# A change to a kernel

A Trainium2 kernel in raw Bass. Each change is traced through the code before it is run; then its result is given, and at the end why.

## The inputs

The reference program's inputs, by name, type and shape:

~~~text
x: float32 [4, 512, 512]
fside_BxSxS_0: float32 [4, 512, 512]
cond_512: float32 [4, 128]
L0_cond_w: float32 [512]
L0_cond_u: float32 [512]
L0_attn_Wq: float32 [512, 512]
L0_attn_Wk: float32 [512, 512]
L0_attn_Wv: float32 [512, 512]
L0_attn_Wg: float32 [512, 512]
L0_attn_Wo: float32 [512, 512]
L0_attn_gamma: float32 [512]
L0_attn_beta: float32 [512]
L0_cond2_w: float32 [512]
L0_cond2_u: float32 [512]
L0_ffn_gate_weight: float32 [16, 512]
L0_ffn_e_score_correction_bias: float32 [16]
L0_ffn_gate_proj: float32 [16, 352, 512]
L0_ffn_up_proj: float32 [16, 352, 512]
L0_ffn_down_proj: float32 [16, 512, 352]
L0_ffn_shared_gate_w: float32 [704, 512]
L0_ffn_shared_up_w: float32 [704, 512]
L0_ffn_shared_down_w: float32 [512, 704]
L1_cond_w: float32 [512]
L1_cond_u: float32 [512]
L1_attn_W_in: float32 [2192, 512]
L1_attn_W_theta: float32 [32, 512]
L1_attn_W_lambda: float32 [16, 512]
L1_attn_W_out: float32 [512, 1024]
L1_attn_B_bias: float32 [1, 64]
L1_attn_C_bias: float32 [1, 64]
L1_attn_A_log: float32 [16]
L1_attn_D_param: float32 [16]
L1_attn_dt_bias: float32 [16]
L1_cond2_w: float32 [512]
L1_cond2_u: float32 [512]
L1_ffn_gate_w: float32 [2048, 512]
L1_ffn_up_w: float32 [2048, 512]
L1_ffn_down_w: float32 [512, 2048]
~~~

## The kernel

This version passes the check below. Parts that the changes do not touch are left out, as marked.

~~~python
from contextlib import ExitStack
import concourse.bass as bass
from concourse import mybir
import numpy as np
F32 = mybir.dt.float32
F32R = mybir.dt.float32r
BF16 = mybir.dt.bfloat16
U32 = mybir.dt.uint32
ALU = mybir.AluOpType
ACT = mybir.ActivationFunctionType
AX = mybir.AxisListType
P = 128
NB, T, D = 4, 512, 512
NC = D // P
NT = T // P
LAYERS = 4
# ... lines 17 to 19 left out
NE, EI, NSH = 16, 352, 2
# ... lines 21 to 42 left out
    def __init__(self, sem, per, unit=1, before=0):
        self.sem, self.per, self.unit, self.before = sem, per, unit, before
    def at(self, b, k):
        return (b * self.per + k + self.before) * self.unit
# ... lines 47 to 59 left out
        row, at, size = np.arange(P), np.arange(P // 2), 1 << i
# ... lines 61 to 85 left out
    at, n = {}, 0
    for k, v in parts.items():
        at[k] = (n, v.shape[1])
# ... lines 89 to 101 left out
def build(nc, A, out, scratch_fq, scratch_mx):
# ... lines 103 to 113 left out
    with ctx:
# ... lines 115 to 118 left out
        def series(name, steps, once=False):
            sem = ctx.enter_context(nc.semaphore(name))
            return [Event(sem, 0 if once else steps, 1, i) for i in range(steps)]
# ... lines 122 to 134 left out
        R = [sb(f"ratio{i}", NC * T) for i in range(LAYERS)]
# ... lines 136 to 151 left out
        gwT = carve(NC * NE)
# ... lines 153 to 175 left out
        tile_tab = comb.bitcast(U), gwT.bitcast(U)
# ... lines 177 to 191 left out
        setup_pe, wo_beta = series("setup_pe", 2, once=True)
        setup_act, wo_scaled = series("setup_act", 2, once=True)
        N1 = 2 * NB * NC
        NPAIR = N1 + NB * NC
        ld_f = [ev(f"ld_f{i}", 1, 16) for i in range(2)]
        r_half, r_scan, r_done = series("r_dve", 3)
        r_ek, r_eu, r_eu2 = series("r_act", 3)
        st_r = [ev(f"st_r{i}", 1, 32) for i in range(2)]
        sig0 = ev("sig0", NC)
        h0_ready = ev("h0_ready", 2)
        x1a = ev("x1a", NC)
        sig1 = ev("sig1", NC)
        x1b = ev("x1b", NC)
        x2_ready = ev("x2_ready", NT)
        sig2 = ev("sig2", NT)
        h2_ready = ev("h2_ready", NT)
        x3_ready = ev("x3_ready", NT)
        sig3 = ev("sig3", NT)
        h_tile = ev("h_tile", NT)
        x4_ready = ev("x4_ready", NC)
        stored = ev("stored", 1, 16)
        prep_ld = [ev(f"prep_ld{i}", 0, 16) for i in range(4)]
        prep_s = ev("prep_s", 0)
        prep_a = ev("prep_a", 0)
        prep_q = ev("prep_q", 0)
        prep_t = ev("prep_t", 0)
        prep_c = ev("prep_c", 0)
        prep_st = [ev(f"prep_st{i}", 0, 16) for i in range(2)]
        NU = NB * NC
        ld_gw = ev("ld_gw", 4, 16)
        g_proj = ev("g_proj", 4)
        g_evac = ev("g_evac", 4)
        g_pool = ev("g_pool", 2)
        g_qe = ev("g_qe", 1)
        g_s = ev("g_s", NL)
        g_upd = ev("g_upd", NL)
        g_mrg = ev("g_mrg", NLM)
        g_rect = ev("g_rect", NL - NLM)
        g_kt = ev("g_kt", 1)
        g_ktm = ev("g_ktm", 1)
        g_kv = ev("g_kv", 1)
        g_sbd = ev("g_sbd", 1)
        g_d = ev("g_d", 1)
        g_dv = ev("g_dv", 1)
        g_y = ev("g_y", 1)
        y_evac = ev("y_evac", 1)
# ... lines 238 to 244 stand in the diff
        m_ht = ev("m_ht", NT)
        m_hrow = ev("m_hrow", NT)
        st_h = [ev(f"st_h{i}", NT // 2, 16) for i in range(2)]
        m_gate = ev("m_gate", ST)
        m_up = ev("m_up", ST)
        m_silu = ev("m_silu", ST)
        m_prod = ev("m_prod", ST)
        m_down = ev("m_down", ST)
        ids_zero = ev("ids_zero", 0, 16)
        ids_put = [ev(f"ids_put{i}", NTK, 16) for i in range(2)]
        relaid = ev("relaid", 0, 16)
        e_tab, e_phys, *e_pad = series("e_tab", 5, once=True)
        ld_ix = [ev(f"ld_ix{i}", 1, 16) for i in range(4)]
        ld_eg = [ev(f"ld_eg{i}", 1, 16) for i in range(3)]
        ld_ed = [ev(f"ld_ed{i}", 1, 32) for i in range(3)]
        e_rows = [ev(f"e_rows{i}", 1, 32) for i in range(2)]
        e_x = ev("e_x", 2)
        e_xt = ev("e_xt", 2)
        e_gate = ev("e_gate", 1)
        e_silu = ev("e_silu", 2)
        e_up = ev("e_up", 2)
        e_int = ev("e_int", 1)
        e_row = ev("e_row", 1)
        e_rowt = ev("e_rowt", 1)
        e_down = ev("e_down", 2)
        e_y = ev("e_y", 2)
        st_y = [ev(f"st_y{i}", 1, 16) for i in range(2)]
        NYG = 6
        y_rows = [ev(f"y_rows{i}", 1, 16) for i in range(NYG)]
        y_acc = ev("y_acc", NB * NTK)
        y_sum = ev("y_sum", NT)
        y_tr = ev("y_tr", NT)
        ld_xb = ev("ld_xb", 1, 16)
        ld_r2 = ev("ld_r2", 1, 16)
        ld_r3 = ev("ld_r3", 1, 16)
        ld_sm = ev("ld_sm", 1, 16)
        ld_sw = ev("ld_sw", 4, 16)
        ld_so = ev("ld_so", 2, 16)
        s_proj, s_ms, s_dtavg, s_perm, s_tm, s_cb = series("s_set_pe", 6)
        s_raw, s_sq, s_th, s_ln, s_rms, s_ea, s_sin, s_exps = series("s_set_act", 8)
        s_v, s_dt, s_cs, s_ang, s_bcn, s_rope, s_tmc, s_cst = series("s_set_dve", 8)
        s_xz = ev("s_xz", NT * 4)
        s_silu = ev("s_silu", NT * 4)
# ... lines 288 to 294 left out
        s_yo = ev("s_yo", NT)
        s_st = ev("s_st", NT - 1)
        s_state = ev("s_state", NT - 1)
        s_gx = ev("s_gx", NT)
        s_dx = ev("s_dx", NT)
        s_xdec = ev("s_xdec", NT - 1)
        s_sdec = ev("s_sdec", NT - 1)
        s_y = ev("s_y", NT)
        s_yss = ev("s_yss", NT)
        s_yr = ev("s_yr", NT)
        s_yn = ev("s_yn", NT)
        s_tr = ev("s_tr", NT)
        s_ynT = ev("s_ynT", NT)
        s_out = ev("s_out", NT)
        ld_fw = [ev(f"ld_fw{s}", 2, 16) for s in range(2)]
        f_tx = ev("f_tx", NT)
        f_vx = ev("f_vx", NT)
        f_qx = ev("f_qx", NT)
        f_tq = ev("f_tq", NT)
        f_xT = ev("f_xT", NT)
        f_gate = ev("f_gate", NT * FB)
        f_mul = ev("f_mul", NT * FB)
        f_gu = ev("f_gu", NT * FB)
        f_silu = ev("f_silu", NT * FB)
        f_q = ev("f_q", NT * FB)
        f_tr = ev("f_tr", NT * FB)
        f_hT = ev("f_hT", NT * FB)
        f_down = ev("f_down", FB - 1 + NC)
        def ch(ap, c):
            return ap[:, c * T:(c + 1) * T]
        def r3(ap, n):
            return ap.rearrange("p (a n) -> p a n", n=n)
        def tile_of(x, k):
            return x[:, 0:NC * T].rearrange("p (c t) -> p c t", c=NC)[:, :, k * P:(k + 1) * P]
        gw = w(0, 4 * NC * P).rearrange("p (m c o) -> p m c o", m=4, c=NC)
        qS, kS, aS = [[w(a + i * T, T) for i in range(2)] for a in (2048, 3072, 4096)]
        qa, tots = w(5120, T), w(5632, T)
        tot, at = [], 0
        for i in range(1, NL + 1):
            tot.append(tots[:, at:at + (T >> i)])
            at += T >> i
        qe = [gla[:, i * 2048:(i + 1) * 2048] for i in range(2)]
        qk, dv, qc = gla[:, 4096:4608], gla[:, 4608:5120], gla[:, 5120:5504]
        Am = [w(6144, 2048), big[:, 0:2048]]
# ... lines 339 to 348 stand in the diff
        X1 = [xT[:, :], w(14848, NC * T)]
        rk = w(3584, 3 * 1024)
        hrow = [w(6656 + s * 512, 512) for s in range(2)]
        shw = [big[:, 2048 + j * (GUW + DW):2048 + (j + 1) * (GUW + DW)] for j in range(ST)]
        sgt = [small2[:, s * T:(s + 1) * T] for s in range(2)]
        inter = [small2[:, (2 + s) * T:(3 + s) * T] for s in range(2)]
        zeros = inter[1][:, 0:NE * CAP // P]
        ekp, eup = (R[2][:, i * 1024:(i + 1) * 1024] for i in range(2))
# ... lines 357 to 363 stand in the diff
        def halves_to(j):
            return sum(half_tile(i) for i in range(j))
        def table_at(j):
            return NWH + halves_to(j) if half_tile(j) else j - halves_to(j)
        def slots_of(j):
            n = table_at(j)
            a = n * SLOTS if n < NWH else NWH * SLOTS + (n - NWH) * HALF
            return slice(a, a + (HALF if half_tile(j) else SLOTS))
        def subs(j):
            return range(1 if half_tile(j) else 2)
        def rows_at(j):
            return 16 * sum(len(subs(i)) for i in range(j % 2, j + 1, 2))
        egu = [w(a, 2 * NC * EC * P).rearrange("p (a o) -> p a o", o=EC * P) for a in (10240, 0, 3584)]
        edn = [w(a, EC * D) for a in (13312, 6656, 8192)]
        hg = [r3(big[:, a:a + 2 * D], D) for a in (768, 9408)]
        yo = [w(14848 + s * 1024, 1024) for s in range(2)]
        xt = [r3(xT[:, s * 1024:(s + 1) * 1024], SLOTS) for s in range(2)]
        einter = [hT[:, s * 768:(s + 1) * 768] for s in range(2)]
        esg = big[:, 0:768]
        def erow(j):
            return einter[j % 2][:, EC * P:EC * P + EI]
        NIN, NQV = 4, 3
        PQ = 2048
        pin = [big[:, PQ + s * 512:PQ + (s + 1) * 512] for s in range(NIN)]
        pq = [big[:, PQ + 2048 + s * 512:PQ + 2560 + s * 512] for s in range(2)]
        pt_ = [big[:, PQ + 3072 + s * 512:PQ + 3584 + s * 512] for s in range(2)]
        pv = [big[:, PQ + 4096 + s * 512:PQ + 4608 + s * 512] for s in range(NQV)]
        pm = [big[:, PQ + 5632 + s * 512:PQ + 6144 + s * 512] for s in range(NQV)]
        pamx = [big[:, PQ + 7168 + s * 64:PQ + 7232 + s * 64] for s in range(NQV)]
        NFQ, NMX = 26, 48
        NPREP = NFQ + NMX
        X2 = [R[0], xT]
        xb = R[1]
        yg = [w(s * 512, 512) for s in range(4)] + [w(14144, 512), small2[:, 2048:2560]]
        yacc = [w(13120 + s * 512, 512) for s in range(2)]
        wzx = big[:, 0:8192].rearrange("p (m c o) -> p m c o", m=4, c=NC)
        wout = big[:, 8192:12288].rearrange("p (m c o) -> p m c o", m=2, c=4)
        wm6 = w(14912, 1024).rearrange("p (c o) -> p c o", c=NC)
        ynT = w(0, 8 * T)
        ynT8 = ynT.rearrange("p (i t) -> p i t", i=8)
        xh = [w(4096 + k * 1024, 1024) for k in range(NT)]
        o = 8192
        Xd = w(o, 1024)
        CB = (6, 5, 4, 6)
# ... lines 408 to 462 left out
        def _(sp):
            for dst, src in ((const[:, :], A["consts"]), (condT, A["condT"]),
                             (wu, A["wu"]), (gwT, A["gwT"]),
# ... lines 466 to 493 left out
            sp.dma_start(r3(X1[0], T), A["xT"][0]).then_inc(ld_x.sem, 16)
# ... lines 495 to 503 left out
            def store_r(m):
                b, _, c = unit_of(m)
                sp.wait_ge(r_done.sem, r_done.at(m, 1))
                for g in range(2):
                    sp.dma_start(d_r[b, g][:, c, :], ch(R[g], c)).then_inc(st_r[m % 2].sem, 16)
# ... lines 509 to 550 left out
            for b in range(NB):
                if b + 1 < NB:
                    if b:
                        sp.wait_ge(st_x1.sem, st_x1.at(b - 1, 1))
                    sp.dma_start(r3(X1[(b + 1) % 2], T), A["xT"][b + 1]).then_inc(ld_x.sem, 16)
# ... lines 556 to 573 left out
                sp.dma_start(d_x[b], r3(X1[b % 2], T)).then_inc(st_x1.sem, 16)
# ... lines 575 to 605 left out
            def load_batch(b):
                sp.dma_start(r3(xb[:, :], T), d_x[b]).then_inc(ld_xb.sem, 16)
                sp.dma_start(r3(R[2][:, :], T), d_r[b, 0]).then_inc(ld_r2.sem, 16)
            def load_r3(b):
                sp.dma_start(r3(R[3][:, :], T), d_r[b, 1]).then_inc(ld_r3.sem, 16)
# ... lines 611 to 639 left out
            for oc in range(NC):
                sp.wait_ge(x4_ready.sem, x4_ready.at(NB - 1, oc + 1))
                sp.dma_start(out[NB - 1][:, oc, :], ch(X2[(NB - 1) % 2], oc)).then_inc(stored.sem, 16)
            sp.wait_ge(stored.sem, 16 * (NB - 1 + NC))
        @block.tensor
        def _(pe):
# ... lines 646 to 648 left out
            def project(u, i):
# ... lines 650 to 657 left out
                for n in range(NT if m == 2 else 1):
                    for k in range(NC):
                        if m == 2:
                            mm = pe.matmul(dst[:, n * P:(n + 1) * P], ch(hT, k)[:, n * P:(n + 1) * P], gw[:, m, k, :],
                                           start=(k == 0), stop=(k == NC - 1))
                        else:
                            mm = pe.matmul(dst, gw[:, m, k, :], ch(hT, k), start=(k == 0), stop=(k == NC - 1))
# ... lines 665 to 717 left out
                    pe.matmul(bank(6)[:, k * P:(k + 1) * P], dv[:, k * P:(k + 1) * P], idn, start=False, stop=False)
                pe.wait_ge(g_sbd.sem, g_sbd.at(u, 1))
                for k in range(NT - 1):
                    mm = pe.matmul(bank(6)[:, (k + 1) * P:(k + 2) * P], Sbd[:, k * P:(k + 1) * P],
                                   qc[:, k * P:(k + 1) * P], start=False, stop=(k == NT - 2))
                mm.then_inc(g_y.sem, 1)
            def chunk(b, c):
                u = b * NC + c
                for i in range(NL):
                    scores(u, i)
                    if i == 0 and c:
                        key_transposes(u - 1)
                    if i == 1 and c:
                        states(u - 1)
                    if i < 3 and c < NC - 1:
                        project(u + 1, i)
                    if i == 3:
                        same_step(u)
                    if i in (3, 4) and c:
                        values(u - 1, range(2 * i - 6, 2 * i - 4))
                    if i == 4 and c:
                        values_end(u - 1)
                    if i == 5 and c < NC - 1:
                        project(u + 1, 3)
                    if b == 0 and c == NC - 1 and i < NC:
                        if i == 0:
                            pe.wait_ge(ld_wo.sem, 32)
                            pe.wait_ge(g_evac.sem, g_evac.at(u, 4))
                        for k in range(NC):
                            mm = pe.matmul(bank(1)[:, i:i + 1], wo[:, k, i * P:(i + 1) * P],
                                           gb[:, NC + k:NC + k + 1], start=(k == 0), stop=(k == NC - 1))
                        if i == NC - 1:
                            mm.then_inc(wo_beta.sem, 1)
                if c == NC - 1:
                    pe.wait_ge(y_evac.sem, y_evac.at(u - 1, 1))
                    for k in range(NC - 1):
                        pe.matmul(bank(0), cst("avg_d"), ch(yT, k), start=(k == 0), stop=False)
                    key_transposes(u)
                    values(u, range(NT))
                    states(u)
                    values_end(u)
            def attention_out(b):
                pe.wait_ge(y_evac.sem, y_evac.at(b * NC + NC - 1, 1))
# ... lines 761 to 784 stand in the diff
                        pe.wait_ge(m_hrow.sem, m_hrow.at(b, t - 1))
                    for c in range(NC):
                        mm = pe.transpose(bank(4 + t % 2)[:, c * P:(c + 1) * P], ch(h1, c)[:, t * P:(t + 1) * P], idn)
                    mm.then_inc(m_ht.sem, 1)
                def shared_down(j):
                    pe.wait_ge(m_prod.sem, m_prod.at(b, j + 1))
                    for oc in range(NC):
                        mm = pe.matmul(bank(oc), shw[j][:, GUW + oc * P:GUW + (oc + 1) * P], inter[j % 2],
                                       start=(j == 0), stop=(j == ST - 1))
                    mm.then_inc(m_down.sem, 1)
                if b == 0:
                    pe.wait_ge(ld_shared.sem, 16 * ST)
                pe.wait_ge(m_hrow.sem, m_hrow.at(b, NT))
                for j in range(ST):
                    for which, event, free in ((0, m_gate, m_silu), (1, m_up, m_prod)):
                        if j:
                            pe.wait_ge(free.sem, free.at(b, j))
                        for k in range(NC):
                            a = (which * NC + k) * P
                            mm = pe.matmul(bank(4 + which), shw[j][:, a:a + P], ch(h1, k),
                                           start=(k == 0), stop=(k == NC - 1))
                        mm.then_inc(event.sem, 1)
                    if j == (0 if b == NB - 1 else 1):
                        pe.wait_ge(m_mask.sem, m_mask.at(b, 1))
                        pe.matmul(bank(7)[:, 64:128], cst("tri"), rk[:, 448:512], start=True, stop=True)
                        pe.matmul(bank(7)[:, 128:192], cst("ones"), rk[:, 448:512], start=True, stop=True)\
                          .then_inc(m_pref.sem, 1)
                    if j:
                        shared_down(j - 1)
                shared_down(ST - 1)
            for b in range(NB):
                pe.wait_ge(h0_ready.sem, h0_ready.at(b, 1))
                pe.wait_ge(ld_gw.sem, ld_gw.at(b * NC, 4))
                if b:
                    pe.wait_ge(m_slot.sem, m_slot.at(b - 1, 1))
                    pe.wait_ge(m_prod.sem, m_prod.at(b - 1, ST))
                for k in range(NC):
                    if k == NC - 1:
                        pe.wait_ge(h0_ready.sem, h0_ready.at(b, 2))
                    for m in PIECES[:2]:
                        mm = pe.matmul(bank(PB0[m]), gw[:, m, k, :], ch(hT, k), start=(k == 0), stop=(k == NC - 1))
                        if k == NC - 1:
                            mm.then_inc(g_proj.sem, 1)
                for i in range(2, 4):
# ... lines 829 to 886 left out
            pe.wait_ge(m_slot.sem, m_slot.at(NB - 1, 1))
# ... lines 888 to 930 left out
            for b in range(NB):
# ... lines 932 to 935 left out
                for i, (a, n) in enumerate(((0, 64), (64, 64), (128, 128))):
                    if b:
                        pe.wait_ge(x4_ready.sem, x4_ready.at(b - 1, i + 1))
                    for k in range(NC):
                        mm = pe.matmul(bank(i, n), wm6[:, k, a:a + n], ch(hT, k), start=(k == 0), stop=(k == NC - 1))
# ... lines 941 to 944 left out
                for i in range(NT * 4):
# ... lines 946 to 977 left out
                    for kk in range(NC):
                        mm = pe.matmul(bank(6 + i % 2), ch(hT, kk)[:, k * P:(k + 1) * P], wzx[:, m, kk, :],
# ... lines 980 to 983 left out
                def x_transpose(t, dst=7):
# ... lines 985 to 989 left out
                    for c in range(NC):
                        mm = pe.transpose(bank(dst)[:, c * P:(c + 1) * P], ch(hT, c)[:, t * P:(t + 1) * P], idn)
# ... lines 992 to 1019 left out
                def out_project(k, half):
# ... lines 1021 to 1026 left out
                    for oc in range(2 * half, 2 * half + 2):
                        for i in range(8):
                            mm = pe.matmul(bank(7)[:, oc * P:(oc + 1) * P], wout[:, i // 4, i % 4, oc * P:(oc + 1) * P],
# ... lines 1030 to 1093 left out
                def f_downs(ib, a=0, e=NT):
                    pe.wait_ge(f_hT.sem, f_hT.at(b, ib * NT + e))
                    t = slice(a * P, e * P)
                    for oc in range(NC):
                        for i in range(4):
                            mm = pe.matmul(bank(oc)[:, t], fw[ib % 2][:, 2, i, oc * P:(oc + 1) * P], hqT[ib % 2][:, i, t],
                                           start=(ib == 0 and i == 0), stop=(ib == FB - 1 and i == 3 and e == NT))
                        if e == NT and (ib == FB - 1 or oc == NC - 1):
# ... lines 1102 to 1151 left out
        def _(act):
            act.wait_ge(setup_pe.sem, setup_pe.at(0, 1))
            act.activation(tf, bank(0)[:, 0:NB], ACT.Sigmoid)
# ... lines 1155 to 1159 left out
            def sigmoids0(b):
# ... lines 1161 to 1163 left out
                for c in range(NC):
                    act.activation(ch(hT, c), ch(X1[b % 2], c), ACT.Sigmoid).then_inc(sig0.sem, 1)
# ... lines 1166 to 1171 left out
            def evacuate(u, i):
# ... lines 1173 to 1178 left out
                if m == 3:
                    q = act.activation(dst, src, ACT.Sigmoid)
# ... lines 1181 to 1210 left out
            def y_out(u):
                act.wait_ge(g_y.sem, g_y.at(u, 1))
                act.activation(ch(yT, u % NC), bank(6), ACT.Copy).then_inc(y_evac.sem, 1)
            for b in range(NB):
                for i in range(3):
                    evacuate(b * NC, i)
                spread(b * NC)
                evacuate(b * NC, 3)
                exps(2 * NC * b + NC + 1)
                for c in range(NC):
                    u = b * NC + c
                    if c:
                        carry_over(u - 1)
                    if c + 1 < NC:
                        for i in range(3):
                            evacuate(u + 1, i)
                        if c == 1:
                            exps(2 * NC * b + NC + 2)
                    elif b == 0:
                        act.wait_ge(wo_beta.sem, wo_beta.at(0, 1))
                        act.activation(wob, bank(1)[:, 0:NC], ACT.Copy)
                        for k in range(NC):
                            q = act.activation(wo[:, k, :], wo[:, k, :], ACT.Copy, scale=gb[:, k:k + 1])
                        q.then_inc(wo_scaled.sem, 1)
                    if c == NC - 1:
                        exps(2 * NC * b + NC + 3)
                    rectangles(u, 4)
                    if c:
                        y_out(u - 1)
                    if c + 1 < NC:
                        spread(u + 1)
                    rectangles(u, 5)
                    if c + 1 < NC:
                        evacuate(u + 1, 3)
                    rectangles(u, 6)
                carry_over(b * NC + NC - 1)
                y_out(b * NC + NC - 1)
                for c in range(NC):
                    act.wait_ge(ln_cent.sem, ln_cent.at(b, c + 1))
                    act.activation(ch(ysq, c), ch(yT, c), ACT.Square).then_inc(ln_sq.sem, 1)
                act.wait_ge(ln_var.sem, ln_var.at(b, 1))
                act.activation(sdv, bank(6), ACT.Sqrt, bias=eps_ln).then_inc(ln_sd.sem, 1)
                if b + 1 < NB:
# ... lines 1254 to 1260 stand in the diff
                    act.wait_ge(m_ht.sem, m_ht.at(b, t + 1))
                    if b or t >= 2:
                        act.wait_ge(st_h[t % 2].sem, st_h[t % 2].at(b, t // 2))
                    act.activation(hrow[t % 2], bank(4 + t % 2), ACT.Copy).then_inc(m_hrow.sem, 1)
                if b + 1 < NB:
                    sigmoids0(b + 1)
                for j in range(ST):
                    act.wait_ge(m_gate.sem, m_gate.at(b, j + 1))
                    if j >= 2:
                        act.wait_ge(m_prod.sem, m_prod.at(b, j - 1))
                    act.activation(sgt[j % 2], bank(4), ACT.Silu).then_inc(m_silu.sem, 1)
                    if j in SHARED_EXPS and b + 1 < NB:
                        exps(2 * NC * (b + 1) + SHARED_EXPS[j])
            def scale_groups(i):
                act.wait_ge(prep_s.sem, i + 1)
                if i < NFQ:
                    for g in range(4):
                        q = act.activation(pv[i % NQV][:, g * P:(g + 1) * P], pin[i % NIN][:, g * P:(g + 1) * P],
                                           ACT.Copy, scale=pamx[i % NQV][:, g:g + 1])
                    act.drain()
                    q = act.activation(pv[i % NQV], pv[i % NQV], ACT.Copy, bias=MAGIC)
                else:
                    q = act.activation(pm[i % NQV], pv[i % NQV], ACT.Copy, scale=2.0 ** 20)
                q.then_inc(prep_a.sem, 1)
            def expert_xt(j):
                for s in subs(j):
                    act.wait_ge(e_x.sem, e_x.at(j, s + 1))
                    if j >= 2:
                        act.wait_ge(e_up.sem, e_up.at(j - 2, 2))
                    act.activation(xt[j % 2][:, :, s * P:(s + 1) * P], r3(bank(2 + s), P), ACT.Copy)\
                       .then_inc(e_xt.sem, 2 // len(subs(j)))
            def expert_y(j):
                for s in subs(j):
                    act.wait_ge(e_down.sem, e_down.at(j, s + 1))
                    if j >= 2:
                        act.wait_ge(st_y[j % 2].sem, 16 * (j // 2))
                    else:
                        act.wait_ge(st_x1.sem, st_x1.at(NB - 1, 1))
                    act.activation(yo[j % 2][:, s * D:(s + 1) * D], bank(s), ACT.Copy)\
                       .then_inc(e_y.sem, 2 // len(subs(j)))
            def prep_out(i):
                act.wait_ge(prep_t.sem, i + 1)
                if i >= 2:
# ... lines 1304 to 1335 left out
            def sigmoid2(b, k):
                act.wait_ge(x2_ready.sem, x2_ready.at(b, k + 1))
                act.activation(tile_of(hT, k), tile_of(X2[b % 2], k), ACT.Sigmoid).then_inc(sig2.sem, 1)
            for k in range(NT):
                sigmoid2(0, k)
            for b in range(NB):
# ... lines 1342 to 1347 left out
                act.activation(lamt, bank(2)[96:96 + SH, :], ACT.Sigmoid).then_inc(s_th.sem, 1)
# ... lines 1349 to 1385 left out
                def sigmoid3(k):
                    act.wait_ge(x3_ready.sem, x3_ready.at(b, k + 1))
                    act.activation(tile_of(hT, k), tile_of(X2[b % 2], k), ACT.Sigmoid).then_inc(sig3.sem, 1)
# ... lines 1389 to 1434 left out
        def _(pool):
# ... lines 1436 to 1440 left out
            for b in range(NB):
# ... lines 1442 to 1457 left out
                pool.wait_ge(m_slot.sem, m_slot.at(b, 1))
# ... lines 1459 to 1509 left out
        def _(dve):
# ... lines 1511 to 1552 left out
            def quotient(g, c):
                return stt(out=ch(R[g], c), in0=nb2[:, 0:T], scalar=1e8, in1=eup[:, 0:T], op0=ALU.min, op1=ALU.mult)
# ... lines 1555 to 1587 left out
            def gate0(b, columns):
                for c in columns:
                    dve.wait_ge(sig0.sem, sig0.at(b, c + 1))
                    q = tt(ch(hT, c), ch(hT, c), ch(R[0], c), ALU.mult)
                    if c >= NC - 2:
                        q.then_inc(h0_ready.sem, 1)
            def ratio_piece(n):
                m, piece = divmod(n, 6)
                b, g, c = unit_of(m)
                dk = decay3[:, b, g * NC + c:g * NC + c + 1]
                def forward(a):
                    half = slice(a * T, (a + 1) * T)
                    dve.tensor_tensor_scan(nf2[:, half], dk.to_broadcast([P, T]), ekp[:, half], 0.0,
                                           ALU.mult, ALU.add)
                def backward(a):
                    half = slice(a * T, (a + 1) * T)
                    return dve.tensor_tensor_scan(nb2[:, half][:, ::-1], dk.to_broadcast([P, T]),
                                                  ekp[:, half][:, ::-1], 0.0, ALU.mult, ALU.add)
                if piece == 0:
                    dve.wait_ge(r_ek.sem, r_ek.at(m, 1))
                    bounded_products(ekp, m)
                    dve.drain()
                    forward(0)
                elif piece == 1:
                    backward(0)
                    forward(1)
                elif piece == 2:
                    backward(1).then_inc(r_scan.sem, 2)
                    dve.wait_ge(r_eu.sem, r_eu.at(m, 1))
                    bounded_products(eup, m)
                elif piece == 3:
                    nf, nb = r3(nf2, T)[:, :, 0:T - 1], r3(nb2, T)[:, :, 1:T]
                    stt(out=nf, in0=nb, scalar=dk, in1=nf, op0=ALU.mult, op1=ALU.add)
                    dve.drain()
                    tt(eup, eup, nf2, ALU.add)
                elif piece == 4:
                    dve.reciprocal(nb2[:, 0:T], eup[:, T:2 * T])
                else:
                    quotient(g, c).then_inc(r_done.sem, 1)
                dve.drain()
            for n in range(6 * NC):
                ratio_piece(n)
            gate0(0, range(NC))
            def attention(b):
# ... lines 1632 to 1650 left out
                            .to_broadcast([P, 8, P // 2 // size, size])
                        for half in range(2):
                            q = dve.copy_predicated(dst[:, 8 * half:8 * half + 8, :, 1, :], mask,
                                                    bank(first + half).rearrange("p (g n l) -> p g n l", g=8, l=size))
                        q.then_inc(g_mrg.sem, 1)
                    dve.drain()
                def block_states(u):
                    dve.wait_ge(g_kv.sem, g_kv.at(u, 1))
                    own = cst("own_head").unsqueeze(1).to_broadcast([P, NT - 1, P])
                    q = tt(r3(Sbd, P), r3(bank(7)[:, 0:3 * P], P), own, ALU.mult)
                    for k in range(1, NT - 1):
                        dve.drain()
                        a, e = Sbd[:, (k - 1) * P:k * P], Sbd[:, k * P:(k + 1) * P]
                        q = stt(out=e, in0=a, scalar=tot[NL - 1][:, k:k + 1], in1=e, op0=ALU.mult, op1=ALU.add)
                    q.then_inc(g_sbd.sem, 1)
                    dve.drain()
                def same_step(u):
                    dve.wait_ge(g_d.sem, g_d.at(u, 1))
                    dve.wait_ge(g_evac.sem, g_evac.at(u, 4))
                    if u:
                        dve.wait_ge(g_y.sem, g_y.at(u - 1, 1))
                    tt(r3(dv, GK), r3(Vt[u % 2], GK), bcast(bank(7)[:, 384:400], GK), ALU.mult).then_inc(g_dv.sem, 1)
                r0 = 6 * (2 * NC * b + NC)
                for n in range(6):
                    ratio_piece(r0 + n)
                for c in range(NC):
                    u = b * NC + c
                    for i in range(NL):
                        level(u, i)
                        if i == 2 and c:
                            block_states(u - 1)
                        if i == 5:
                            same_step(u)
                        if i in LEVEL_PIECES[c]:
                            ratio_piece(r0 + LEVEL_PIECES[c][i])
                ratio_piece(r0 + 20)
                block_states(b * NC + NC - 1)
                ratio_piece(r0 + 21)
                dve.wait_ge(ln_mean.sem, ln_mean.at(b, 1))
                for c in range(NC):
                    tt(ch(yT, c), ch(yT, c), bank(0), ALU.subtract).then_inc(ln_cent.sem, 1)
                for n in (22, 23):
                    ratio_piece(r0 + n)
# ... lines 1694 to 1702 stand in the diff
                    tt(ch(ysq, oc), bank(OB[oc]), sdv, ALU.mult)
# ... lines 1704 to 1716 stand in the diff
                sfc, pr, grp, gcm, grk = rk[:, 64:128], rk[:, 128:224], rk[:, 224:240], rk[:, 240:304], rk[:, 304:320]
                gcm2, rnk, wsum, mask = rk[:, 320:384], rk[:, 384:448], rk[:, 512:520], rk[:, 448:512]
                cmp, cmp2 = rk[:, 1024:2048], rk[:, 2048:3072]
                dve.wait_ge(m_score.sem, m_score.at(b, 1))
                tt(r3(sfc, NE), r3(sc, NE), gate_bias.unsqueeze(1).to_broadcast([P, NT, NE]), ALU.add)
                dve.drain()
                s4, p6 = r3(sfc, 4), r3(pr, 6)
                tt(p6[:, :, 0:3], s4[:, :, 0:3], s4[:, :, 1:4], ALU.add)
                tt(p6[:, :, 3:5], s4[:, :, 0:2], s4[:, :, 2:4], ALU.add)
                tt(p6[:, :, 5:6], s4[:, :, 0:1], s4[:, :, 3:4], ALU.add)
                dve.drain()
                dve.tensor_reduce(grp, p6, AX.X, ALU.max)
                dve.drain()
                def ranks(val, n, c1, c2, low, rank):
                    v3 = r3(val, n)
                    others = v3.unsqueeze(2).to_broadcast([P, NT, n, n])
                    own = v3.unsqueeze(3).to_broadcast([P, NT, n, n])
                    f4 = [x.rearrange("p (t i j) -> p t i j", t=NT, i=n) for x in (c1, c2)]
                    lw = low.rearrange("p (i j) -> p i j", i=n).unsqueeze(1).to_broadcast([P, NT, n, n])
                    tt(f4[0], others, own, ALU.is_gt)
                    tt(f4[1], others, own, ALU.is_ge)
                    dve.drain()
                    tt(f4[1], f4[1], lw, ALU.mult)
                    dve.drain()
                    tt(c1, c1, c2, ALU.max)
                    dve.drain()
                    dve.tensor_reduce(rank, r3(c1, n), AX.X, ALU.add)
                    dve.drain()
                ranks(grp, 4, gcm, gcm2, cst("low4"), grk)
                ts(grk, grk, 1.5, None, ALU.is_lt)
                dve.drain()
                tt(r3(sfc, 4), r3(sfc, 4), bcast(grk, 4), ALU.mult)
                dve.drain()
                ranks(sfc, NE, cmp, cmp2, cst("low16"), rnk)
                ts(mask, rnk, TOPK - 0.5, None, ALU.is_lt).then_inc(m_mask.sem, 1)
                dve.drain()
                tt(sc, sc, mask, ALU.mult)
                dve.drain()
                dve.tensor_reduce(wsum[:, 0:4], r3(sc, NE), AX.X, ALU.add)
                dve.drain()
                ts(wsum[:, 0:4], wsum[:, 0:4], 1e-20, None, ALU.add)
                dve.drain()
                dve.reciprocal(wsum[:, 4:8], wsum[:, 0:4])
# ... lines 1760 to 1767 left out
            def picks(b):
                sc, cmp, cmp2 = comb, rk[:, 1024:2048], rk[:, 2048:3072]
                dims = [P, NT, TOPK, NE]
                choice, picked = (x[:, 0:NTK * NE].rearrange("p (t c e) -> p t c e", t=NT, c=TOPK) for x in (cmp, cmp2))
                def pick(dst, src):
                    tt(picked, choice, src, ALU.mult)
                    dve.drain()
                    dve.tensor_reduce(dst[:, b * NTK:(b + 1) * NTK], r3(cmp2[:, 0:NTK * NE], NE), AX.X, ALU.add)
                    dve.drain()
                pick(wsel, r3(sc, NE).unsqueeze(2).to_broadcast(dims))
                pick(sel_e, cst("eidx").unsqueeze(1).unsqueeze(1).to_broadcast(dims))
            def place(b):
# ... lines 1780 to 1795 left out
                dve.tensor_copy(slot_u[b % 2], dst).then_inc(m_slot.sem, 1)
# ... lines 1797 to 1847 left out
                ts(tq[:, NWH:NTL], tq[:, NWH:NTL], float(NE * CAP - HALF), None, ALU.min)
                dve.tensor_copy(tile_tab[0][:, 0:NTL], te)
                dve.drain()
                dve.tensor_copy(tile_tab[1][:, 0:NTL], tq).then_inc(e_tab.sem, 1)
            def slot_table(whole, wend, oend, wskip, row, orow):
                NALL = NB * NTK
                dims = [P, NALL, NE]
                shift, odd_shift = (gla[:, (9 + i) * NE:(10 + i) * NE] for i in range(2))
                edge, off, odd_off, phys = (gla[:, 512 + i * NALL:512 + (i + 1) * NALL] for i in range(4))
                own, picked = gla[:, 1024:1024 + NALL * NE], gla[:, 2560:2560 + NALL * NE]
                tt(r3(own, NE), bcast(sel_e, NE), cst("eidx").unsqueeze(1).to_broadcast(dims), ALU.is_equal)
                stt(out=shift, in0=wend, scalar=float(SLOTS), in1=row, op0=ALU.mult, op1=ALU.subtract)
                ts(odd_shift, wend, float(SLOTS), None, ALU.mult)
                dve.drain()
                stt(out=odd_shift, in0=oend, scalar=float(HALF), in1=odd_shift, op0=ALU.mult, op1=ALU.add)
                dve.drain()
                ts(odd_shift, odd_shift, -1.0, float(NSLOT), ALU.mult, ALU.add)
                dve.drain()
                for dst, coef in ((edge, row), (off, shift), (odd_off, odd_shift)):
                    tt(r3(picked, NE), r3(own, NE), coef.unsqueeze(1).to_broadcast(dims), ALU.mult)
                    dve.drain()
                    dve.tensor_reduce(dst, r3(picked, NE), AX.X, ALU.add)
                    dve.drain()
                tt(edge, sel_slot, edge, ALU.is_ge)
                tt(phys, off, sel_slot, ALU.add)
                dve.drain()
                tt(edge, edge, odd_off, ALU.mult)
                dve.drain()
                tt(phys, phys, edge, ALU.add)
                dve.drain()
                dve.tensor_copy(physu, phys).then_inc(e_phys.sem, 1)
            def pads(i):
                dve.memset(egu[i][:, :, EI:EC * P], 0.0)
                dve.memset(edn[i][:, 2 * D:3 * D], 0.0).then_inc(e_pad[i].sem, 1)
            for b in range(NB):
                attention(b)
                route(b)
                last = b == NB - 1
                if b == 0:
                    dve.wait_ge(ids_zero.sem, 16)
                for j in range(ST):
                    dve.wait_ge(m_silu.sem, m_silu.at(b, j + 1))
                    dve.wait_ge(m_up.sem, m_up.at(b, j + 1))
                    if j >= 2:
# ... lines 1892 to 1900 stand in the diff
                        starts = expert_starts()
                        tile_tables(*starts)
                    if last and j == 2:
                        pads(0)
                        dve.wait_ge(st_h[0].sem, st_h[0].at(NB - 1, 2))
                        dve.wait_ge(st_h[1].sem, st_h[1].at(NB - 1, 2))
                        pads(1)
                    if last and j == 3:
                        slot_table(*starts)
                    if not last and j:
                        for n in SHARED_PIECES[j]:
                            ratio_piece(6 * (2 * NC * b + NC) + n)
                            if n == 41:
                                gate0(b + 1, range(NC - 1))
                if not last:
                    gate0(b + 1, range(NC - 1, NC))
                dve.wait_ge(m_down.sem, m_down.at(b, ST))
                x = X1[b % 2]
                for oc in range(NC):
                    tt(ch(x, oc), ch(x, oc), bank(oc), ALU.add).then_inc(x1b.sem, 1)
                dve.drain()
                if last:
                    pads(2)
            def block_scales(i):
                dve.wait_ge(prep_ld[i % NIN].sem, 16 * (i // NIN + 1))
                src, amx = pin[i % NIN], pamx[i % NQV]
                nbk, low, top = (4, 1e-10, 1.0 / 7.0) if i < NFQ else (512 // QB, 1e-30, 1.0 / 448.0)
                dve.tensor_reduce(amx[:, 0:nbk], r3(src, 512 // nbk), AX.X, ALU.max, apply_absolute_value=True)
                dve.drain()
                if i < NFQ:
                    ts(amx[:, nbk:2 * nbk], amx[:, 0:nbk], low, top, ALU.max, ALU.mult)
                else:
                    ts(amx[:, nbk:2 * nbk], amx[:, 0:nbk], top, low, ALU.mult, ALU.max)
                dve.drain()
                q = dve.reciprocal(amx[:, 0:nbk], amx[:, nbk:2 * nbk])
                if i >= NFQ:
                    dve.drain()
                    q = tt(r3(pv[i % NQV], QB), r3(src, QB), bcast(amx[:, 0:16], QB), ALU.mult)
                q.then_inc(prep_s.sem, 1)
                dve.drain()
            def round_blocks(i):
                v, m, amx = pv[i % NQV], pm[i % NQV], pamx[i % NQV]
                dve.wait_ge(prep_a.sem, i + 1)
                if i < NFQ:
# ... lines 1945 to 1998 left out
            def gate2(b, k):
# ... lines 2000 to 2002 left out
                tt(tile_of(hT, k), tile_of(hT, k), tile_of(R[2], k), ALU.mult).then_inc(h2_ready.sem, 1)
# ... lines 2004 to 2010 left out
            for b in range(NB):
# ... lines 2012 to 2098 left out
                def gate3(k):
# ... lines 2100 to 2102 left out
                    tt(tile_of(hT, k), tile_of(hT, k), tile_of(R[3], k), ALU.mult).then_inc(h_tile.sem, 1)
# ... lines 2104 to 2193 left out
                for oc in range(NC):
                    dve.wait_ge(f_down.sem, f_down.at(b, FB - 1 + oc + 1))
                    x = ch(X2[b % 2], oc)
                    tt(x, x, bank(oc), ALU.add).then_inc(x4_ready.sem, 1)
                dve.drain()
def host_arrays(i):
# ... lines 2200 to 2221 left out
    r["gwT"] = ct(k_major(i["L0_ffn_gate_weight"]).reshape(P, NC * NE))
# ... lines 2223 to 2255 left out
~~~

## The check

Each version is built for the chip and then run in the instruction-level simulator with its race detector on. The run must end, and the outputs must be finite and agree with the reference within bounds. A version can fail by a data race, a semaphore race, a deadlock, NaN or inf, wrong values, a read of memory that it has not written, or a refusal by the build. The simulator fills memory that was never written with NaN and refuses most reads of bytes that still belong to an earlier tile. The race detector takes semaphore waits and drains, with what follows from them, as order. Queue order serves between TensorE's matmuls and transposes, except in the row-tile case below; on another engine it does not order a compute instruction's write after an earlier compute instruction's read, whatever the distance. It also counts as data races, when nothing orders them, two engines on one PSUM bank and 32-partition quadrant, reads included; two matmuls from different row tiles of one tiling mode into one bank and quadrant; and two Pool instructions in which different Q7 cores both read or both write the same 16 partitions, the cores being counted from each operand's start partition. A wait on an engine's compute instruction covers its earlier compute instructions. Most reads of SBUF or PSUM bytes last written under another tensor's name are refused, padding included.

## Change 1, to the kernel above

~~~diff
--- before.py
+++ after.py
@@ -238,7 +238,7 @@
         ld_wo = ev("ld_wo", 0, 16)
         ln_mean, ln_var, m_logit, m_pref = series("row_pe", 4)
         ln_sd, m_score = series("row_act", 2)
-        h1_ready, m_mask, m_slot = series("row_dve", 3)
+        *h1_ready, m_mask, m_slot = series("row_dve", NC + 2)
         ln_cent = ev("ln_cent", NC)
         ln_sq = ev("ln_sq", NC)
         o_done = ev("o_done", NC)
@@ -339,10 +339,10 @@
         Vt = [w(10240 + i * T, T) for i in range(2)]
         ktm, Sbd = w(11264, 3 * P), w(11648, 3 * P)
         PIECES = (3, 0, 1, 2)
-        OB = (1, 2, 3, 7)
+        OB = (7, 1, 2, 3)
         yT = w(8192, NC * T)
-        h1 = yT
         ysq = w(10240, NC * T)
+        H1 = [ysq] * (NB - 1) + [R[0]]
         sdv = w(12288, T)
         wo = w(12800, NC * D).rearrange("p (c o) -> p c o", c=NC)
         PB0 = (6, 5, 4, 7)
@@ -357,7 +357,7 @@
         nf2, nb2 = (R[3][:, i * 1024:(i + 1) * 1024] for i in range(2))
         fch = [big[:, 11264 + s * T:11264 + (s + 1) * T] for s in range(2)]
         LEVEL_PIECES = [{i: 6 + 4 * c + n for n, i in enumerate((0, 1, 4, 5))} for c in range(NC - 1)] + [{3: 18, 4: 19}]
-        SHARED_PIECES = (range(29, 30), range(30, 34), range(34, 36), range(36, 40), range(40, 44), range(44, 48))
+        SHARED_PIECES = (range(26, 28), range(28, 34), range(34, 36), range(36, 40), range(40, 44), range(44, 48))
         SHARED_EXPS = {1: 1, 3: 2, 4: 3, 5: 4}
         def half_tile(j):
             return j % 4 == 3 and j // 4 < NHF
@@ -761,24 +761,26 @@
                 pe.matmul(bank(0), cst("avg_d"), ch(yT, NC - 1), start=False, stop=True).then_inc(ln_mean.sem, 1)
                 if b == 0:
                     pe.wait_ge(wo_scaled.sem, wo_scaled.at(0, 1))
-                for k in range(NC):
-                    pe.wait_ge(ln_cent.sem, ln_cent.at(b, k + 1))
-                    for oc in range(NC):
+                for oc in range(NC):
+                    for k in range(NC):
+                        if oc == 0:
+                            pe.wait_ge(ln_cent.sem, ln_cent.at(b, k + 1))
                         mm = pe.matmul(bank(OB[oc]), wo[:, k, oc * P:(oc + 1) * P], ch(yT, k),
                                        start=(k == 0), stop=(k == NC - 1))
-                        if k == NC - 1:
-                            mm.then_inc(o_done.sem, 1)
-                    if k == 0:
+                    mm.then_inc(o_done.sem, 1)
+                    if oc == 0:
                         for q in range(NC):
                             pe.wait_ge(ln_sq.sem, ln_sq.at(b, q + 1))
                             mm = pe.matmul(bank(6), cst("avg_d"), ch(ysq, q), start=(q == 0), stop=(q == NC - 1))
                         mm.then_inc(ln_var.sem, 1)
             def route_and_share(b):
-                pe.wait_ge(h1_ready.sem, h1_ready.at(b, 1))
-                for t in range(NT):
-                    for k in range(NC):
+                h1 = H1[b]
+                for k in range(NC):
+                    pe.wait_ge(h1_ready[k].sem, h1_ready[k].at(b, 1))
+                    for t in range(NT):
                         mm = pe.matmul(bank(7)[:, t * NE:(t + 1) * NE], ch(h1, k)[:, t * P:(t + 1) * P],
-                                       gwT[:, k * NE:(k + 1) * NE], start=(k == 0), stop=(k == NC - 1))
+                                       gwT[:, k * NE:(k + 1) * NE], start=(k == 0 and t == 0),
+                                       stop=(k == NC - 1 and t == NT - 1))
                 mm.then_inc(m_logit.sem, 1)
                 for t in range(NT):
                     if t >= 2:
@@ -1254,7 +1256,7 @@
                     exps(2 * NC * (b + 1))
                 for c in range(NC):
                     act.wait_ge(x1a.sem, x1a.at(b, c + 1))
-                    act.activation(ch(h1, c), ch(X1[b % 2], c), ACT.Sigmoid).then_inc(sig1.sem, 1)
+                    act.activation(ch(H1[b], c), ch(X1[b % 2], c), ACT.Sigmoid).then_inc(sig1.sem, 1)
                 act.wait_ge(m_logit.sem, m_logit.at(b, 1))
                 act.activation(comb, bank(7)[:, 0:NT * NE], ACT.Sigmoid).then_inc(m_score.sem, 1)
                 for t in range(NT):
@@ -1694,9 +1696,9 @@
                 dve.wait_ge(ln_sd.sem, ln_sd.at(b, 1))
                 dve.reciprocal(sdv, sdv)
                 dve.drain()
-                if b + 1 < NB:
-                    for n in (24, 25):
-                        ratio_piece(r0 + n)
+                def gate1(c):
+                    dve.wait_ge(sig1.sem, sig1.at(b, c + 1))
+                    tt(ch(H1[b], c), ch(H1[b], c), ch(R[1], c), ALU.mult).then_inc(h1_ready[c].sem, 1)
                 x = X1[b % 2]
                 for oc in range(NC):
                     dve.wait_ge(o_done.sem, o_done.at(b, oc + 1))
@@ -1704,13 +1706,12 @@
                     dve.drain()
                     stt(out=ch(x, oc), in0=ch(ysq, oc), scalar=wob[:, oc:oc + 1], in1=ch(x, oc),
                         op0=ALU.add, op1=ALU.add).then_inc(x1a.sem, 1)
-                dve.drain()
-                for c in range(NC):
-                    dve.wait_ge(sig1.sem, sig1.at(b, c + 1))
-                    q = tt(ch(h1, c), ch(h1, c), ch(R[1], c), ALU.mult)
-                q.then_inc(h1_ready.sem, 1)
+                    if oc:
+                        gate1(oc - 1)
+                gate1(NC - 1)
+                dve.drain()
                 if b + 1 < NB:
-                    for n in (26, 27, 28):
+                    for n in (24, 25):
                         ratio_piece(r0 + n)
             def route(b):
                 sc = comb
@@ -1892,9 +1893,10 @@
                         dve.wait_ge(m_down.sem, m_down.at(b, j - 1))
                     tt(inter[j % 2], sgt[j % 2], bank(5), ALU.mult).then_inc(m_prod.sem, 1)
                     if j == 0:
+                        picks(b)
                         if not last:
-                            ratio_piece(6 * (2 * NC * b + NC) + SHARED_PIECES[0][0])
-                        picks(b)
+                            for n in SHARED_PIECES[0]:
+                                ratio_piece(6 * (2 * NC * b + NC) + n)
                     if j == (0 if last else 2):
                         place(b)
                     if last and j == 1:
~~~

### Trace

1. Hunks in order.
 - `row_dve` goes from 3 to 6 steps; `h1_ready` becomes a list of four events.
 - `OB` becomes (7,1,2,3). `h1 = yT` (w 8192..10240) becomes `H1`: `ysq` (w 10240..12288) for b=0..2, `R[0]` for b=3.
 - `SHARED_PIECES` starts 26..27, 28..33.
 - `attention_out` runs oc outside and k inside; the variance matmuls follow oc=0.
 - The logits run k outside and t inside, with one start and one stop for bank 7.
 - ACT writes `H1[b]`.
 - DVE interleaves `gate1` with the output chunks; pieces 24,25 move after the gates, and 26..28 leave `attention`.
 - `picks(b)` moves before the ratio pieces at j=0.

2. Semaphore counts. `Event(sem, steps, 1, i)` gives `h1_ready[k].at(b,1)` = 6b+k+1, `m_mask` 6b+5, `m_slot` 6b+6. DVE increments per batch are four in `gate1` (c=0..3), one at `ts(mask, ...)` and one in `place`: six, in that order. For b=0 the values are 1,2,3,4,5,6; for b=3, 19..24. Only DVE raises the semaphore in the printed lines, so no other engine's increment can meet a wait. `o_done` still gets four per batch, now one at the end of each oc.

3. Output projection. At oc=0, PE waits for `ln_cent` 1..4 in turn and writes bank 7. Could DVE still be reading bank 7 for `block_states` or `same_step`? Both come earlier on DVE than the subtract that raises `ln_cent`, and a wait covers the earlier instructions. The variance then goes to bank 6 after `ln_sq`, which ACT raises after `y_out` has read bank 6. DVE waits for `ln_sd`, which needs `ln_var`, raised right after oc=0; nothing in that chain needs a later oc. While PE fills bank 1, DVE reads bank 7 after `o_done` 1: different banks. The last trip has DVE reading bank 3 after PE finished it.

4. `ysq` as h1. Chunk c sees: ACT Square, PE variance read, DVE `tt(ch(ysq, oc), bank(OB[oc]), sdv)`, DVE `stt` read, ACT sigmoid write, DVE gate in place, PE reads. PE read to DVE write is ordered by `ln_var`, then `ln_sd`. The `stt` read to ACT write is ordered by `x1a.at(b, c + 1)`, which that very `stt` raises. ACT to DVE is ordered by `sig1.at(b, c+1)`, and DVE to PE by `h1_ready[c]`. The drain between `tt` and `stt` remains. At oc=1, `gate1(0)` needs `sig1` 1, which needs `x1a` 1, already raised, so no cycle forms; `gate1(3)` follows the loop likewise.

5. Does anything overwrite `ysq` while h1 lives? `Vt` is 10240..11264, `ktm` 11264..11648, `Sbd` 11648..12032. These are next-batch writes. PE reaches the next projections after all h1 matmuls on its queue and after `m_prod.at(b - 1, ST)`; evacuation follows `g_proj`, whose wait covers those earlier PE reads. `sdv` starts at 12288 and `hrow` is 6656..7680, both outside.

6. Last batch. `egu[0]` is w(10240, 3072), and `pads(0)` writes it at j=2, which would have hit h1 in `ysq`; `R[0]` avoids that. Is `R[0]` free for b=3? Its last ratio readers are the `gate0(3, ...)` calls in batch 2 on DVE, before the `x1a` increments that ACT awaits. Pieces r0+0..23 of b=3 are units 28..31; unit 4 is the first `R[1]` unit by the same count, and pieces 24.. are skipped by `b + 1 < NB`. Later DVE work on `R[0]` comes after `m_down.at(3, ST)`, so PE has finished. The prefetch lines that could touch `R[0]` are left out; the printed X2 uses belong to later phases.

7. Is `R[0]` legal as a matmul operand? `sb` is left out. `d_x` is stored by the SP queue from `X1[b % 2]`, meaning `xT` or `w(14848, ...)`, and loaded into `xb = R[1]` by the same queue. The Trainium skill's DMA page states that casting in a DMA is for GpSimd only, so R and `w` share a dtype. `ch(R[0], c)` already slices that handle. Each of the four chunks is written by its sigmoid before it is read.

8. Logits in bank 7. The first matmul, k=0 t=0, starts; its output covers 128 partitions, so by the Trainium skill's PSUM page the written-bits of the whole bank clear on all four quadrants. Then t=1..3 at k=0 find clear bits and overwrite; k=1..3 add. Sixteen matmuls, correct sums. With a start on each t at k=0 the later starts would only have cleared bits of t=0 and spoiled k=1; the single start is what this order requires. Does PE write bank 7 while DVE reads it? DVE's bank 7 read is at oc=0, before `gate1(0)`, and PE waits for `h1_ready[0]`. Later DVE reads are banks 1,2,3. Transposes into banks 4,5 come after `h1_ready[3]`, and `shared_down` into banks 0..3 after `m_prod`, past all those reads.

9. Moved ratio pieces. Could ACT stall in `exps(8)` on pieces 24,25, now placed behind the gates that need ACT's sigmoids? These pieces carry no printed increment: unit increments are 2 at piece 26 and 1 at piece 29, matching the three steps of `r_dve`. So ACT cannot need them, and unit 7 ended at piece 23, before the `ln_sd` wait. `exps` itself is left out.

10. Piece 28,29 at j=1: ACT issues silu j=1, then `exps(9)`, which may need `r_done` of unit 8. DVE at j=1 needs only `m_silu` 2 and `m_up` 2, then runs 28,29 and raises `r_done`; piece 30 then waits for `r_ek` of unit 9. ACT is free to give it. PE's up matmul at j=1 needs `m_prod` 1, raised before `picks`. No cycle. The sets cover 26..47 once each, and 41 still lies in the j=4 set.

11. `picks` earlier. It writes rk 2048..2432 and `wsel`, `sel_e`; the mask at 448..512, which PE reads, is untouched. The drain formerly supplied by piece 29 no longer precedes it. Lines 1760 to 1767 end `route` and are hidden; in batch 3 the old version already ran `picks` straight after the `m_prod` multiply, in the same sequence, so that adjacency was already exercised by the race detector. A drain after the gates now stands before piece 24.

12. Weighing. No printed line yields a fault. The riskiest new access is PE's early bank 7 logits beside DVE's reads of the projection; `pe.wait_ge(h1_ready[k].sem, ...)` with `OB[0] = 7` closes it. Next is `R[0]` in batch 3, closed by `x1a` and `m_down`. A remaining doubt is hidden uses of `R[0]` or `h1_ready`. The forecast is a pass.

Verdict before the run: it passes the check (chance of passing: 86 in 100).

### Result

The version passed the check. It also gave the right result on a Trainium2 chip.

## Why change 1 passed

A near version failed with a data race:

~~~text
RaceCondition: Single-core race (core 0)
WRITE(sb_work) without proper synchronization with prior op READ(sb_work) which is PE instruction #1922, but this WRITE is only synchronized with PE instructions through #1917.
Prior Instruction I-6485 :  PE Matmult wait:S[m_silu]>=21 out=[dt.float32@bank4_set:[[512, 128], [1, 512]]] in=[dt.float32@sb_work_set+10240:[[17408, 128], [1, 512]], dt.float32@sb_parts_set+6656:[[12288, 128], [1, 128]]] start_tensor_calc=True stop_tensor_calc=False tile_size=(128, 128) tile_position=(0, 0) 
Current Instruction I-20571 : DVE Memset out=[dt.float32@sb_work_set+10592:[[17408, 128], [384, 8], [1, 32]]] mode=Const constant=0 
~~~

From that version to this one:

~~~diff
--- before.py
+++ after.py
@@ -343,5 +343,5 @@
         yT = w(8192, NC * T)
         ysq = w(10240, NC * T)
-        h1 = ysq
+        H1 = [ysq] * (NB - 1) + [R[0]]
         sdv = w(12288, T)
         wo = w(12800, NC * D).rearrange("p (c o) -> p c o", c=NC)
@@ -775,4 +775,5 @@
                         mm.then_inc(ln_var.sem, 1)
             def route_and_share(b):
+                h1 = H1[b]
                 for k in range(NC):
                     pe.wait_ge(h1_ready[k].sem, h1_ready[k].at(b, 1))
@@ -1256,5 +1257,5 @@
                 for c in range(NC):
                     act.wait_ge(x1a.sem, x1a.at(b, c + 1))
-                    act.activation(ch(h1, c), ch(X1[b % 2], c), ACT.Sigmoid).then_inc(sig1.sem, 1)
+                    act.activation(ch(H1[b], c), ch(X1[b % 2], c), ACT.Sigmoid).then_inc(sig1.sem, 1)
                 act.wait_ge(m_logit.sem, m_logit.at(b, 1))
                 act.activation(comb, bank(7)[:, 0:NT * NE], ACT.Sigmoid).then_inc(m_score.sem, 1)
@@ -1698,5 +1699,5 @@
                 def gate1(c):
                     dve.wait_ge(sig1.sem, sig1.at(b, c + 1))
-                    tt(ch(h1, c), ch(h1, c), ch(R[1], c), ALU.mult).then_inc(h1_ready[c].sem, 1)
+                    tt(ch(H1[b], c), ch(H1[b], c), ch(R[1], c), ALU.mult).then_inc(h1_ready[c].sem, 1)
                 x = X1[b % 2]
                 for oc in range(NC):
~~~

The place where it could most easily have broken is the last batch. `egu[0]` begins at `w(10240, ...)`, the same columns as `ysq`. With `last and j == 2`, DVE runs `pads(0)`, whose `dve.memset(egu[i][:, :, EI:EC * P], 0.0)` starts at 10240 + 352 = 10592 and writes 8 rows of 32 columns, 384 apart.

The near version kept `h1 = ysq` in every batch. Its message names that memset, and a PE matmul reading 512 columns from 10240, which is chunk 0 of `ysq`, with `S[m_silu]>=21`. Taking `ST` as 6, the length of `SHARED_PIECES`, `m_silu.at(3, 3)` is 3·6 + 3 = 21, so the read is the first gate matmul of j=3. The furthest PE work that DVE had waited for at j=2 was the up matmuls of j=2; the four matmuls of `shared_down(1)` stand between them and the read, so its order reached PE #1917 and not #1922. The rule is the message's: the write must be synchronized with that read.

`H1 = [ysq] * (NB - 1) + [R[0]]` moves the batch 3 copy out of those bytes for ACT, DVE and PE alike. In the kernel before the change, `h1 = yT` at 8192 to 10240 ended where `egu[0]` begins. `R[0]` is free then: its last printed reads before that are the `gate0(3, ...)` calls in batch 2 (`store_r` and `X2` use it in later phases), and batch 3 ratio units 28 to 31 fill `R[1]`.

The trace in hindsight. The forecast was right. Step 6 decided it: it named `egu[0]`, `pads(0)` at j=2 and the escape to `R[0]`, which is the near version's race. Step 12 nevertheless ranked bank 7 above it.

One side remark is false. Step 8: starts on every t "would only have cleared bits of t=0". The starts at t=1, 2 and 3 together clear the bits of t=0, 1 and 2. The printed code has one start, so nothing followed from it.

Steps 7, 9 and 11 leaned on left-out lines (`sb`, `exps`, the end of `route`), and step 6 left the prefetches open. The pass settles these doubts for this run of the check, including `picks` without piece 29's drain. The chip's right result is separate evidence.

To carry over. When a buffer's lifetime is moved onto other columns, list every later-phase view that overlaps those columns and find, in the last batch, the first early write into them, such as padding memsets. Check that the writer has waited for the last reader, or that the last batch uses another buffer whose own readers are done.
